# A change to a kernel

A Trainium2 kernel in raw Bass. Each change is traced through the code before it is run; then its result is given, and at the end why.

## The kernel

This version passes the check below. Parts that the changes do not touch are left out, as marked.

~~~python
import math
from contextlib import ExitStack
import concourse.bass as bass
import concourse.mybir as mybir
P = 128
D = 128
J = 4
V = 2
KEPT = 50
AV = 2
R = 4
CH = P * J
# ... lines 13 to 20 left out
SKIP = 1 << 20
# ... lines 22 to 33 left out
REC_KEY, REC_OTHER, REC_ID, REC_WEIGHT, REC = 0, 1, 2, 3, 4
class Shapes:
    def __init__(self, n_nodes, n_edges):
        self.N, self.E = n_nodes, n_edges
# ... lines 38 to 46 left out
        self.T = self.echunks * J
# ... lines 48 to 67 left out
    counts = counts or [n] * len(phases)
# ... lines 69 to 78 left out
class Chain:
    def __init__(self, eng, sem, per):
        self.eng, self.sem, self.per = eng, sem, per
        self.base, self.n = 0, 0
    def step(self, c):
        self.base, self.n = c * self.per, 0
    def link(self, ins):
        ins.then_inc(self.sem, 1)
        self.n += 1
        assert self.n <= self.per
        self.eng.wait_ge(self.sem, self.base + self.n)
class Stage:
    def __init__(self, nc, name):
        self.nc, self.name, self.stack, self.sems = nc, name, ExitStack(), []
# ... lines 93 to 99 left out
    def sb(self, name, shape, dt=F32):
        return self.stack.enter_context(self.nc.sbuf_tensor(f"{self.name}_{name}", shape, dt))
    def ps(self, name, shape, dt=F32):
        return self.stack.enter_context(self.nc.psum_tensor(f"{self.name}_{name}", shape, dt))
    def sem(self, name):
        s = self.nc.alloc_semaphore(f"{self.name}_{name}")
        self.sems.append(s)
        return s
    def run(self):
        return self.nc.Block()
# ... lines 110 to 140 left out
            def _(dve):
                dve.wait_ge(made, 15)
                nc.vector.tensor_copy(k.ident16[:], k.ident[:]).then_inc(seen, 1)
                dve.wait_ge(seen, 1)
class SortState:
    def __init__(self, stack, nc, s, name):
        def sb(x, shape, dt=F32):
            return stack.enter_context(nc.sbuf_tensor(f"{name}_{x}", shape, dt))
        self.key, self.high, self.low = (sb(x, [P, 2 * P]) for x in ("key", "high", "low"))
        self.recs = sb("recs", [P, 2 * P, REC])
        self.iota = sb("iota", [P, HI], F16)
        self.starts = sb("starts", [P, HALVES * LO])
class KeyCounts:
    def __init__(self, nc, st, k, s, hold, key, other, weight, rec):
        self.nc, self.k, self.s, self.hold = nc, k, s, hold
        self.key, self.other, self.weight, self.rec = key, other, weight, rec
# ... lines 157 to 167 left out
        self.psT = [st.ps(f"psT{i}", [P, 2 * P]) for i in range(2)]
        self.count = st.ps("count", [P, HALVES * LO])
        (self.loaded, self.cleared, self.chain, self.split, self.turned, self.taken, self.iotas, self.hot, self.counted,
         self.totals, self.offsets, self.started, self.padded, self.pad_sent) = (
            st.sem(x) for x in ("loaded", "cleared", "chain", "split", "turned", "taken", "iotas", "hot", "counted",
                                "totals", "offsets", "started", "padded", "pad_sent"))
        self.n_loads = 3 * ((1 if self.halves[0][1] else 0) + (1 if self.halves[1][1] else 0) + (1 if self.rem else 0))
    def sp_load(self, sp):
# ... lines 176 to 178 left out
        for a, src in ((0, self.key), (1, self.other)):
# ... lines 180 to 211 left out
    def dve_split(self, dve):
        nc, hold, asf = self.nc, self.hold, self.asf
# ... lines 214 to 247 left out
    def dve_starts(self, dve):
        nc = self.nc
        dve.wait_ge(self.counted, self.s.tiles)
        count = self.count[:].rearrange("p (b l) -> p b l", b=HALVES)
# ... lines 252 to 269 left out
        last = nc.tensor.matmul(count[:, b * LO:(b + 1) * LO], high[:, b * P:(b + 1) * P], low, start=False, stop=False,
                                skip_group_check=True)
# ... lines 272 to 275 left out
class KeyPlaces:
    def __init__(self, nc, st, k, s, hold, key, rec):
        self.nc, self.k, self.s, self.hold, self.key, self.rec = nc, k, s, hold, key, rec
        self.hot_hi, self.hot_lo = st.sb("hot_hi", [P, R, HI], BF16), st.sb("hot_lo", [P, R, LO], BF16)
        self.table, self.hotT = st.sb("table", [P, R, HALVES * LO]), st.sb("hotT", [P, R, HI])
        self.keys, self.last_keys = st.sb("keys", [P, R, 2 * P], I32), st.sb("last_keys", [P, 2 * P], I32)
# ... lines 282 to 284 left out
        self.count = st.ps("count", [P, HALVES * LO])
# ... lines 286 to 297 left out
    def sp_last_keys(self, sp):
        nc, s, first = self.nc, self.s, (self.pairs - 1) * 2 * P
# ... lines 300 to 346 left out
    def pe_update(self, pe, c, u, q):
# ... lines 348 to 354 left out
        add_counts(nc, self.count, self.hot_hi[:, w, :], self.hot_lo[:, w, :]).then_inc(self.updated, 1)
# ... lines 356 to 363 left out
    def act_copies(self, act, c, u, q):
# ... lines 365 to 367 left out
        nc.scalar.copy(self.table[:, w, :], self.count[:]).then_inc(self.copied, 1)
        act.wait_ge(self.hotT_ps, t + 1)
        nc.scalar.copy(self.hotT[:, w, :], self.psH[q][:]).then_inc(self.hotT_sb, 1)
def place_edges(nc, k, s, hold, key, rec):
    with Stage(nc, f"place_{key.tensor.name}") as st:
        places = KeyPlaces(nc, st, k, s, hold, key, rec)
        with st.run() as block:
            @block.sync
            def _(sp):
                places.sp_last_keys(sp)
                each(sp, places.pairs, lambda c, u: places.sp_keys(sp, c, u), R)
            @block.gpsimd
            def _(pool):
                places.pool_clear(pool)
                places.pool_send(pool)
            @block.vector
            def _(dve):
                each_phases(dve, places.pairs, [(2, lambda c, u: places.dve_place(dve, c, u)), (0, lambda c, u: places.dve_hot(dve, c, u)),
                                                (1, lambda c, u: places.dve_look(dve, c, u))], R)
            @block.tensor
            def _(pe):
                places.pe_seed(pe)
                each_phases(pe, places.pairs, [(0, lambda c, u: places.pe_update(pe, c, u, 0)), (1, lambda c, u: places.pe_look(pe, c, u, 1)),
                                               (0, lambda c, u: places.pe_update(pe, c, u, 1)), (0, lambda c, u: places.pe_look(pe, c, u, 0))], R)
            @block.scalar
            def _(act):
                def copies(c, u):
# ... lines 395 to 481 stand in the diff
            return stack.enter_context(nc.sbuf_tensor(name, shape, dt))
        self.ident, self.ident16 = sb("ident", [P, P]), sb("ident16", [P, P], BF16)
        self.ones = sb("ones", [P, P])
        self.lower, self.strict = sb("lower", [P, P]), sb("strict", [P, P])
        self.shift, self.unshift = sb("shift", [P, P]), sb("unshift", [P, P])
        self.e_first = sb("e_first", [P, 1])
        self.eps_col, self.half_col = sb("eps_col", [P, 1]), sb("half_col", [P, 1])
class Plan:
    def __init__(self, stack, nc, s, name):
        def sb(n, shape, dt=F32):
            return stack.enter_context(nc.sbuf_tensor(f"{name}_{n}", shape, dt))
        T = s.T
        self.name = name
        self.key, self.other, self.edge = sb("key", [P, T], U32), sb("other", [P, T], U32), sb("edge", [P, T], U32)
        self.last = sb("last", [P, T], U32)
        self.weight = sb("weight", [P, T])
        self.same = sb("same", [P, T])
        self.first = sb("first", [P, T])
        self.count, self.inv = sb("count", [P, T]), sb("inv", [P, T])
        self.carry = sb("carry", [P, P])
        self.cont, self.through = sb("cont", [P, 1]), sb("through", [P, 1])
# ... lines 503 to 511 left out
    for u, sem in enumerate(sems):
        eng.wait_ge(sem, -(-(n - u) // len(sems)) * 16 * per)
class Norm:
    def __init__(self, nc, st, k):
# ... lines 516 to 519 left out
        self.scale = st.sb("ln_scale", [P, R, J])
        self.bias = st.sb("ln_bias", [P, R, J])
        self.halves, self.moments, self.roots, self.coefs = (st.sem("ln_halves"), st.sem("ln_moments"),
# ... lines 523 to 546 left out
    def act_apply(self, act, h, x, c, u):
        act.wait_ge(self.coefs, c + 1)
        for j in range(J):
            last = self.nc.scalar.activation(h[:, j, :], x[:, j, :], ACT.Relu, bias=self.bias[:, u, j:j + 1],
                                             scale=self.scale[:, u, j:j + 1])
# ... lines 552 to 564 left out
def first_norm(nc, k, s, x, H, hold, key, other, weight, rec):
    X = 2 * R
    with Stage(nc, "norm0") as st:
# ... lines 568 to 573 left out
        counts = KeyCounts(nc, st, k, s, hold, key, other, weight, rec)
        n = s.chunks
        assert n * 2 == s.tiles
        with st.run() as block:
            @block.sync
            def _(sp):
# ... lines 580 to 583 left out
                def store(c, u):
                    sp.wait_ge(h_done, c + 1)
                    sp.dma_start(rows(H, c), h[:, u % R]).then_inc(hs[u % R], 16)
# ... lines 587 to 590 left out
            def _(pool):
                counts.pool_clear(pool)
            @block.vector
            def _(dve):
# ... lines 595 to 601 left out
                def coefs(c, u):
# ... lines 603 to 609 left out
            def _(act):
                def root(c, u):
                    norm.act_root(act, c, u % R)
                def apply(c, u):
                    sent(act, hs, c, u % R)
                    norm.act_apply(act, h[:, u % R], xin[:, u], c, u % R).then_inc(h_done, 1)
                each_phases(act, n, [(1, root), (2, apply)], X)
            @block.tensor
            def _(pe):
                counts.pe_turn(pe)
                each(pe, s.tiles, lambda t, u: counts.pe_count(pe, t, u), R)
                counts.pe_starts(pe)
def column(v):
# ... lines 623 to 629 stand in the diff
        add_chain, step = st.sem("add_chain"), st.sem("step")
# ... lines 631 to 636 stand in the diff
        psY = [st.ps(f"psY{i}", [P, CH]) for i in range(2)]
        hl, ys = ([st.sem(f"{v}{i}") for i in range(R)] for v in ("hl", "ys"))
        H_ps, H_sb, Y_ps, Y_sb = (st.sem(v) for v in ("H_ps", "H_sb", "Y_ps", "Y_sb"))
        n, quads, m = s.echunks, s.tiles // R, s.chunks
        assert s.tiles % R == 0 and quads <= n and m * 2 == s.tiles
# ... lines 642 to 647 stand in the diff
                    sp.dma_start(h[:, u], rows(H, c)).then_inc(hl[u], 16)
                def store(c, u):
                    sp.wait_ge(Y_sb, c + 1)
                    sp.dma_start(rows(Y, c), y[:, u]).then_inc(ys[u], 16)
                each_phases(sp, m, [load, (4, store)], R)
                counts.sp_end(sp)
# ... lines 654 to 663 left out
                    nc.scalar.copy(y[:, u].rearrange("p j d -> p (j d)"), psY[u % 2][:]).then_inc(Y_sb, 1)
                each_phases(act, m, [(1, take_turned), (2, take)], R)
# ... lines 666 to 672 stand in the diff
                    for q in range(J):
                        gather_rows(pool, got_rows[:, c % R, q, :], H, plan.other[:, c * J + q:c * J + q + 1], bound, got[c % R])
            @block.vector
            def _(dve):
# ... lines 677 to 682 stand in the diff
                    ch.step(c)
                    for q in range(J):
                        ch.link(nc.vector.scalar_tensor_tensor(
                            edges[:, bass.ds((c * J + q + 1) * D, D)], edges[:, bass.ds((c * J + q) * D, D)],
                            plan.same[:, bass.ds(c * J + q, 1)], got_rows[:, u, q, :], ALU.mult, ALU.add))
                def hot(c, u):
                    for q in range(R):
                        counts.dve_hot(dve, c * R + q, q)
                each_pair(dve, [(0, hot, quads), (0, add, n)])
                counts.dve_starts(dve)
                dve.wait_ge(carried, 1)
                nc.vector.tensor_copy(carry[:], psC[:]).then_inc(fetched, 1)
# ... lines 695 to 700 stand in the diff
                        counts.pe_count(pe, c * 2 + q, u % 2 * 2 + q)
                def turn(c, u):
                    landed(pe, hl, c, u)
                    after(pe, H_sb, c - 1)
                    for j in range(J):
                        last = nc.tensor.transpose(psH[u % 2][:, j * P:(j + 1) * P], h[:, u, j, :], k.ident[:])
                    last.then_inc(H_ps, 1)
                def product(c, u):
                    pe.wait_ge(H_sb, c + 1)
                    after(pe, Y_sb, c - 1)
                    rows_product(nc, psY[u % 2], hT[:, u % 2], mix.w, mix.ones, mix.bias[:].rearrange("p j d -> p (j d)")).then_inc(Y_ps, 1)
                each_phases(pe, m, [(0, count), (1, turn), (2, product)], R)
                counts.pe_starts(pe)
                pe.wait_ge(add_chain, n * J)
                nc.tensor.matmul(psC[:], plan.carry[:], edges[:, s.T * D:], start=True, stop=True).then_inc(carried, 1)
def split_bias(nc, dve, done, whole, rest, parts):
    n = 0
    for i in range(3):
        row0 = slice(32 * i, 32 * i + 1)
        nc.vector.tensor_copy(parts[:, 1, :], whole[:] if i == 0 else rest[:]).then_inc(done, 1)
# ... lines 721 to 723 left out
        nc.vector.tensor_tensor(rest[:], whole[:] if i == 0 else rest[:], parts[:, 1, :], ALU.subtract).then_inc(done, 1)
# ... lines 725 to 727 left out
def attend(nc, k, s, plan, L0, H, Y, edges, carry):
    A = 16
    G = 4
    with Stage(nc, "attend") as st:
# ... lines 732 to 734 left out
        mean, diag = st.sb("mean", [P, G, D]), st.sb("diag", [P, G, D])
        weight = st.sb("weight", [P, s.T])
# ... lines 737 to 740 left out
        top, total, inv = (st.sb(x, [P, 2 * G, HEADS]) for x in ("top", "total", "inv"))
# ... lines 742 to 746 left out
        psT = [st.ps(f"psT{i}", [P, 2 * D]) for i in range(2)]
# ... lines 748 to 770 left out
        with st.run() as block:
            @block.sync
            def _(sp):
                for dst, src in ((wqv[:, 0:D], L0["wq"][:, :]), (wqv[:, D:2 * D], L0["wv"][:, :]), (wk[:], L0["wk"][:, :]),
                                 (wo[:], L0["wo"][:, :])):
                    sp.dma_start(dst, src).then_inc(weights, 16)
                sp.wait_ge(blank, 3)
                for i in range(3):
                    for a, name in enumerate(("bq", "bv", "bk", "bo")):
                        sp.dma_start(bias[32 * i:32 * i + 1, a * D:(a + 1) * D], row(L0[name])).then_inc(biases, 16)
# ... lines 781 to 889 left out
            def _(pe):
# ... lines 891 to 908 left out
                def mix(t, u):
# ... lines 910 to 929 left out
def node_moments(nc, k, s, Y, U, g1, be1, scale, offset, hold, key, rec):
    with Stage(nc, "moments") as st:
# ... lines 932 to 934 left out
        gain, shift, std = st.sb("gain", [P, 1]), st.sb("shift", [P, 1]), st.sb("std", [P, 1])
        places = KeyPlaces(nc, st, k, s, hold, key, rec)
        psT = [st.ps(f"psT{i}", [P, CH]) for i in range(2)]
        weights, T_ps, T_sb, stat, moments, root, chain = (
            st.sem(x) for x in ("weights", "T_ps", "T_sb", "stat", "moments", "root", "chain"))
# ... lines 940 to 943 left out
        with st.run() as block:
            @block.sync
            def _(sp):
                sp.dma_start(gain[:], column(g1)).then_inc(weights, 16)
                sp.dma_start(shift[:], column(be1)).then_inc(weights, 16)
                places.sp_last_keys(sp)
                def load(c, u):
                    after(sp, T_ps, c - R + 1)
                    sp.dma_start(y[:, u], rows(Y, c)).then_inc(yl[u], 16)
                def store(c, u):
                    sp.wait_ge(T_sb, c + 1)
                    sp.dma_start(U[bass.ds(c * P, P), :], turned[:, u, :]).then_inc(us[u], 16)
# ... lines 956 to 958 left out
            def _(pool):
                places.pool_clear(pool)
                places.pool_send(pool)
# ... lines 962 to 976 left out
            def _(act):
                def take(c, u):
                    act.wait_ge(stat, c + 1)
                    sent(act, us, c, u)
                    nc.scalar.copy(turned[:, u, :], psT[u % 2][:]).then_inc(T_sb, 1)
                each_phases(act, n, [(0, lambda c, u: places.act_copies(act, c, u, 0)), (2, take),
                                     (0, lambda c, u: places.act_copies(act, c, u, 1))], R)
                act.wait_ge(moments, 1)
                nc.scalar.activation(std[:], mv[:, 1:2], ACT.Sqrt, bias=k.eps_col[:]).then_inc(root, 1)
            @block.vector
            def _(dve):
                def measure(c, u):
                    dve.wait_ge(T_ps, c + 1)
                    out = stats[:].rearrange("p c x -> p (c x)")[:, bass.ds(c * 6, 6)]
                    real = psT[u % 2][:]
                    if isinstance(c, int) and c == n - 1:
                        real = real.rearrange("f (j p) -> f j p", j=J)[:, :, 0:s.tp]
                    nc.vector.bn_stats(out, real).then_inc(stat, 1)
                each_phases(dve, n, [(2, lambda c, u: places.dve_place(dve, c, u)), (0, lambda c, u: places.dve_hot(dve, c, u)),
                                     (1, measure), (1, lambda c, u: places.dve_look(dve, c, u))], R)
                dve.wait_ge(stat, n)
                nc.vector.bn_aggr(mv[:], stats[:].rearrange("p c x -> p (c x)")).then_inc(moments, 1)
# ... lines 999 to 1005 stand in the diff
        t = st.sb("t", [P, R, CH])
        g = st.sb("g", [P, 2, M, CH])
# ... lines 1008 to 1010 left out
        gain, shift, std = st.sb("gain", [P, 1]), st.sb("shift", [P, 1]), st.sb("std", [P, 1])
        stats, mv = st.sb("stats", [P, s.chunks, 6]), st.sb("mv", [P, 2])
        psG = [st.ps(f"psG{i}", [P, CH]) for i in range(M)]
        psU = [st.ps(f"psU{i}", [P, CH]) for i in range(2)]
# ... lines 1015 to 1017 left out
        T_sb, G_ps, G_sb, U_ps, U_sb, stat, moments, root, chain = (
            st.sem(x) for x in ("T_sb", "G_ps", "G_sb", "U_ps", "U_sb", "stat", "moments", "root", "chain"))
# ... lines 1020 to 1025 stand in the diff
        with st.run() as block:
            @block.gpsimd
# ... lines 1028 to 1034 stand in the diff
                    for v in range(AV):
                        gather_rows(pool, attr_rows[:, t % R, v, :], attr, plan.edge[:, t * AV + v:t * AV + v + 1], bound,
# ... lines 1037 to 1042 stand in the diff
                                     (gain[:], column(L0["g2"])), (shift[:], column(L0["be2"]))):
                        sp.dma_start(dst, src).then_inc(weights, 16)
                def load(c, u):
                    after(sp, T_sb, c - R + 1)
                    sp.dma_start(y[:, u, :], U[bass.ds(c * P, P), :]).then_inc(yl[u], 16)
                def store(c, u):
                    sp.wait_ge(U_sb, c + 1)
                    sp.dma_start(U[bass.ds(c * P, P), :], u_sb[:, u, :]).then_inc(us[u], 16)
                def keep(c, u):
                    landed(sp, attr_got, c, u, AV)
                    sp.dma_start(attr_sorted[bass.ds(c * P, P), :].rearrange("p (v g) -> p v g", v=AV),
                                 attr_rows[:, u]).then_inc(attr_kept[u], 16)
                each_phases(sp, n, [(0, load), (2, keep), (3, store)], R)
                for t in range(n, pairs):
                    keep(t, t % R)
                all_landed(sp, attr_kept, pairs)
# ... lines 1059 to 1066 stand in the diff
                        nc.tensor.matmul(psG[m][:], w1[:, m * P:(m + 1) * P], t[:, u, :], start=True, stop=True).then_inc(G_ps, 1)
                def down(c, u):
                    after(pe, U_sb, c - 1)
# ... lines 1070 to 1075 left out
            def _(act):
                act.wait_ge(weights, 16 * 6)
                def turn(c, u):
                    landed(act, yl, c, u)
                    after(act, U_sb, c - R + 1)
                    nc.scalar.activation(t[:, u, :], y[:, u, :], ACT.Identity, bias=offset[:], scale=scale[:]).then_inc(T_sb, 1)
                def step(c, u):
# ... lines 1083 to 1086 left out
                    if not (isinstance(c, int) and c == n - 1):
                        turn(c + 1, (u + 1) % R)
                turn(0, 0)
                each(act, n, step, R)
                act.wait_ge(moments, 1)
# ... lines 1092 to 1097 stand in the diff
                    sent(dve, us, c, u)
                    nc.vector.scalar_tensor_tensor(u_sb[:, u, :], psU[u % 2][:], b2[:], t[:, u, :], ALU.add, ALU.add).then_inc(U_sb, 1)
                    dve.wait_ge(U_sb, c + 1)
                    out = stats[:].rearrange("p c x -> p (c x)")[:, bass.ds(c * 6, 6)]
                    real = u_sb[:, u, :]
                    if isinstance(c, int) and c == n - 1:
                        real = real.rearrange("f (j p) -> f j p", j=J)[:, :, 0:s.tp]
                    nc.vector.bn_stats(out, real).then_inc(stat, 1)
# ... lines 1106 to 1110 left out
def gather_rows(pool, dst, table, idx, bound, sem):
# ... lines 1112 to 1114 left out
def scatter_rows(pool, table, src, idx, bound, sem):
    pool.indirect_dma_start(out=table, out_offset=bass.IndirectOffsetOnAxis(ap=idx, axis=0),
                            in_=src, in_offset=None, bounds_check=bound, oob_is_err=False).then_inc(sem, 16)
class HeadMix:
    def __init__(self, stack, nc):
        self.w = stack.enter_context(nc.sbuf_tensor("mix_w", [P, D], F32))
        self.bias = stack.enter_context(nc.sbuf_tensor("mix_bias", [P, J, D], BF16))
        self.ones = stack.enter_context(nc.sbuf_tensor("mix_ones", [P, P], BF16))
def shared_rows(nc, k, L0, L1, L3, shift_rows, still_rows, mix):
    with Stage(nc, "shared") as st:
# ... lines 1125 to 1134 left out
        ps = st.ps("ps", [P, D])
        loaded, logs, done, product, made = (st.sem(v) for v in ("loaded", "logs", "done", "product", "made"))
        with st.run() as block:
            @block.sync
            def _(sp):
                sp.dma_start(w[:], L3["lin_w"][:, :]).then_inc(loaded, 16)
                sp.dma_start(b1[:], column(L3["lin2_b"])).then_inc(loaded, 16)
                with nc.allow_non_contiguous_dma("a bias to all partitions"):
                    sp.dma_start(b2[:], row(L3["lin_b"]).broadcast_to([P, D])).then_inc(loaded, 16)
                    sp.dma_start(shift_rows[:], row(L1["b2"]).broadcast_to([P, D])).then_inc(loaded, 16)
                for dst, src in ((wv_sb, L0["wv"][:, :]), (wo_sb, L0["wo"][:, :]), (bv_sb, column(L0["bv"]))):
                    sp.dma_start(dst[:], src).then_inc(weights, 16)
                sp.wait_ge(blank, 4)
                for i in range(3):
                    sp.dma_start(bo_sb[32 * i:32 * i + 1, :], row(L0["bo"])).then_inc(weights, 16)
                sp.wait_ge(loaded, 64)
            @block.gpsimd
            def _(pool):
                pool.memset(bo_sb[:], 0.0).then_inc(blank, 1)
                pool.memset(bv_cols[:], 0.0).then_inc(blank, 1)
                pool.memset(parts[:], 0.0).then_inc(blank, 1)
                pool.memset(mix.ones[:], 1.0).then_inc(blank, 1)
                pool.iota(headi[:], [[-1, D]], base=D, channel_multiplier=1).then_inc(prep, 1)
            @block.scalar
            def _(act):
                act.wait_ge(loaded, 64)
                nc.scalar.activation(mag[:], b1[:], ACT.Abs).then_inc(logs, 1)
                act.wait_ge(logs, 1)
                nc.scalar.activation(dec[:], mag[:], ACT.Exp, scale=-1.0).then_inc(logs, 1)
                act.wait_ge(logs, 2)
                nc.scalar.activation(log[:], dec[:], ACT.Ln, bias=k.half_col[:], scale=0.5).then_inc(logs, 1)
# ... lines 1166 to 1207 left out
def second_norm(nc, k, s, x, U, XH, shift_rows, scale2, offset2):
    with Stage(nc, "norm1") as st:
# ... lines 1210 to 1217 left out
        with st.run() as block:
# ... lines 1219 to 1261 left out
            def _(dve):
# ... lines 1263 to 1268 left out
                def coefs(c, u):
# ... lines 1270 to 1276 left out
class LayerWeights:
    def __init__(self, stack, nc):
        def sb(x, shape):
            return stack.enter_context(nc.sbuf_tensor(f"layer_{x}", shape, F32))
        self.w1, self.w2, self.b1, self.eps1 = sb("w1", [P, D]), sb("w2", [P, D]), sb("b1", [P, 1]), sb("eps1", [P, 1])
def in_ring(f):
    return lambda c, u: f(c, u % R)
def edge_messages(nc, k, s, plan, L1, XH, H, out, own, edges, carry, still_rows, layer):
    E = 4
    with Stage(nc, "edge1") as st:
# ... lines 1287 to 1295 left out
        psS, psD, psM, psR, psT, psA = (st.ps(v, [P, CH]) for v in ("psS", "psD", "psM", "psR", "psT", "psA"))
        psB = [st.ps(f"psB{i}", [P, CH]) for i in range(2)]
        got, kept = ([st.sem(f"{v}{i}") for i in range(E)] for v in ("got", "kept"))
        weights, tick, e_turned, S_sb, D_sb, M_ps, M_sb, R_ps, chain, zeroed, carried, taken = (
# ... lines 1300 to 1480 left out
        last = nc.vector.scalar_tensor_tensor(into[:, j, :], carry[:], plan.first[:, bass.ds(c * J + j, 1)],
                                              edges[:, bass.ds((c * J + j + 1) * D, D)], ALU.mult, ALU.add)
# ... lines 1483 to 1493 left out
        psT, psA, psB = ([st.ps(f"{v}{i}", [P, CH]) for i in range(2)] for v in ("psT", "psA", "psB"))
# ... lines 1495 to 1511 left out
            def _(pool):
                bound = pool.to_reg(s.N - 1)
                for c in range(n):
                    pool.wait_ge(h_done, c + 1)
                    pool.sem_inc(tick, 1)
                    for j in range(J):
                        scatter_rows(pool, H, h2[:, c % R, j, :], plan.last[:, c * J + j:c * J + j + 1], bound, put[c % R])
                all_landed(pool, put, n, J)
# ... lines 1520 to 1580 left out
    def __init__(self, st):
        self.junk, self.scaled = st.sb("f_junk", [P, V, D]), st.sb("f_scaled", [P, V, D])
        self.dot, self.x2, self.prod, self.be, self.share = (
            st.sb(f"f_{v}", [P, V]) for v in ("dot", "x2", "prod", "be", "share"))
        self.den, self.cut, self.inv, self.al, self.al2, self.be2 = (
            st.sb(f"f_{v}", [P, V]) for v in ("den", "cut", "inv", "al", "al2", "be2"))
# ... lines 1587 to 1591 left out
    same, m2 = lanes_at(plan.same, t), lanes_at(norms, t)
# ... lines 1593 to 1608 left out
        last = nc.vector.tensor_scalar(b.scaled[:, v, :], m(v), b.be2[:, v:v + 1], None, ALU.mult)
# ... lines 1610 to 1612 left out
        last = nc.vector.scalar_tensor_tensor(out(v), state(v), b.al2[:, v:v + 1], b.scaled[:, v, :], ALU.mult, ALU.add)
    return last
class Lanes:
    def __init__(self, s, edges, late, state):
        self.n = s.T // V
        self.edges, self.late, self.state = edges, late, state
# ... lines 1619 to 1638 left out
        prod, den, cut, inv, part = (st.sb(v, [P, J]) for v in ("prod", "den", "cut", "inv", "part"))
# ... lines 1640 to 1649 left out
        tick, sq_done, dot_done, chain, coef, tmp_done, m_done, norm_done = (
            st.sem(v) for v in ("tick", "sq_done", "dot_done", "chain", "coef", "tmp_done", "m_done", "norm_done"))
# ... lines 1652 to 1656 left out
            def _(sp):
                for c in range(chunks):
                    landed(sp, got, c, c % G, 2 * J)
                    sp.dma_start(rows(own, c), got_rows[:, c % G, 1]).then_inc(kept[c % G], 16)
                all_landed(sp, kept, chunks)
# ... lines 1662 to 1795 left out
    T = s.T
# ... lines 1797 to 1816 left out
        xy, prod, less, den, capped, inv, part = (
            st.sb(v, [P, B]) for v in ("xy", "prod", "less", "den", "capped", "inv", "part"))
        al, be = st.sb("al", [P, 2, B]), st.sb("be", [P, 2, B])
        xin, y = st.sb("xin", [P, 2, J, D]), st.sb("y", [P, 2, J, D])
        psC, psF = st.ps("psC", [P, D]), st.ps("psF", [P, 1])
# ... lines 1822 to 1831 left out
        sq_done, dot_done, chain, coef, tmp_done, res_done = (
            st.sem(v) for v in ("sq_done", "dot_done", "chain", "coef", "tmp_done", "res_done"))
# ... lines 1834 to 1879 left out
            def _(pool):
                bound = pool.to_reg(s.N - 1)
                for i, c in enumerate(order):
                    pool.wait_ge(y_done, i + 1)
                    pool.sem_inc(tick, 1)
                    for j, (v, t) in enumerate(lanes.tiles(c)):
                        scatter_rows(pool, out, y[:, i % 2, j, :], plan.last[:, v * n + t:v * n + t + 1], bound, put[i % 2])
                all_landed(pool, put, len(order), J)
# ... lines 1888 to 1898 left out
                            def link(ins):
                                ins.then_inc(slow_chain, 1)
                                count[0] += 1
                                dve.wait_ge(slow_chain, r * whole + t * per + (1 + count[0]))
# ... lines 1903 to 2127 left out
    def __init__(self, nc, st, k, b, ring):
        self.nc, self.b, self.k, self.ring = nc, b, k, ring
        self.v, self.mag, self.dec, self.log = (st.sb(x, [P, ring, CH]) for x in ("ssp_v", "ssp_mag", "ssp_dec", "ssp_log"))
        self.taken, self.a, self.e, self.logged, self.used = (
            st.sem(x) for x in ("ssp_taken", "ssp_a", "ssp_e", "ssp_logged", "ssp_used"))
# ... lines 2133 to 2148 left out
class LastWeights:
    def __init__(self, stack, nc):
        def sb(x, shape, dt=F32):
            return stack.enter_context(nc.sbuf_tensor(f"last_{x}", shape, dt))
        self.w1, self.w2, self.b1 = sb("w1", [P, D]), sb("w2", [P, D]), sb("b1", [P, 1])
        self.wide16, self.ones16 = sb("wide16", [P, J, D], BF16), sb("ones16", [P, P], BF16)
def filter_messages(nc, k, s, plan, L3, attr_sorted, out, edges, carry, still_rows, ends):
    T = s.T
    with Stage(nc, "edge3") as st:
        rows_in = st.sb("rows", [P, R, J, D])
        moved, hin = st.sb("moved", [P, R, J, D]), st.sb("hin", [P, R, J, D])
        attr_in = st.sb("attr", [P, R, J, D])
# ... lines 2161 to 2165 left out
        vlog, scale = st.sb("vlog", [P, J]), st.sb("scale", [P, 2, J])
# ... lines 2167 to 2178 left out
        chain, zeroed, carried, taken, turns, cos_done, sin_done, shift_ps, shifted, stepped = (
            st.sem(v) for v in ("chain", "zeroed", "carried", "taken", "turns", "cos_done", "sin_done", "shift_ps", "shifted", "stepped"))
# ... lines 2181 to 2184 left out
        with st.run() as block:
# ... lines 2186 to 2219 left out
            def _(act):
# ... lines 2221 to 2256 left out
                def apply(c, u):
                    act.wait_ge(bias_done, c + 1)
                    after(act, H_ps, c - R + 1)
                    for j in range(J):
                        last = nc.scalar.activation(hin[:, u, j, :], moved[:, u, j, :], ACT.Relu, bias=cut_bias[:, u, j:j + 1],
                                                    scale=cut_scale[:, u, j:j + 1])
# ... lines 2263 to 2386 left out
def last_update(nc, k, s, plan, stream, out, edges, carry, ends):
    with Stage(nc, "update3") as st:
# ... lines 2389 to 2393 left out
        psT, psA, psB = ([st.ps(f"{v}{i}", [P, CH]) for i in range(2)] for v in ("psT", "psA", "psB"))
# ... lines 2395 to 2398 left out
        with st.run() as block:
            @block.sync
            def _(sp):
                def load(c, u):
                    after(sp, y_done, c - R + 1)
                    sp.dma_start(xin[:, u], tile_rows(stream, s, c)).then_inc(xl[u], 16)
                each(sp, n, load, R)
            @block.gpsimd
            def _(pool):
                bound = pool.to_reg(s.N - 1)
                for c in range(n):
                    pool.wait_ge(y_done, c + 1)
                    pool.sem_inc(tick, 1)
                    for j in range(J):
                        scatter_rows(pool, out, y[:, c % R, j, :], plan.last[:, c * J + j:c * J + j + 1], bound, put[c % R])
                all_landed(pool, put, n, J)
# ... lines 2415 to 2433 left out
            def _(act):
                act.preload_act_table_set(EXP_LN_SET)
                def take(c, u):
                    act.wait_ge(T_ps, c + 1)
                    after(act, A_ps, c - R + 1)
                    nc.scalar.copy(sT[:, u, :], psT[u % 2][:]).then_inc(T_sb, 1)
# ... lines 2440 to 2463 left out
def program(nc, a, t):
    s = Shapes(a["x"].shape[0], a["src"].shape[0])
    L0 = {n[7:]: v for n, v in a.items() if n.startswith("L0_gnn_")}
    with ExitStack() as stack:
        k = Constants(stack, nc)
        make_constants(nc, k)
        edges = stack.enter_context(nc.sbuf_tensor("edges", [P, (s.T + 1) * D], F32))
        carry = stack.enter_context(nc.sbuf_tensor("carry", [P, D], F32))
        coefs = [stack.enter_context(nc.sbuf_tensor(f"bn_{x}", [P, 1], F32)) for x in ("scale1", "offset1", "scale2", "offset2")]
# ... lines 2473 to 2476 left out
        dst_sort = SortState(turning, nc, s, "dst_sort")
        mix = HeadMix(turning, nc)
        shared_rows(nc, k, L0, L1, L3, shift_rows, still_rows, mix)
        with ExitStack() as inner:
            src_plan = Plan(inner, nc, s, "src")
            with ExitStack() as sorting:
# ... lines 2483 to 2496 stand in the diff
            edge_messages(nc, k, s, dst_plan, L1, t["XH"], t["H"], t["out"], t["own"], edges, carry, still_rows, layer)
            edge_update(nc, k, s, dst_plan, layer, t["H"], t["own"], t["kept"], edges, carry, still_rows)
        with ExitStack() as inner:
            norms = inner.enter_context(nc.sbuf_tensor("norms", [P, s.T], F32))
            lengths = inner.enter_context(nc.sbuf_tensor("lengths", [P, s.T], F32))
            late = inner.enter_context(nc.sbuf_tensor("late", [P, V * (s.T // V - KEPT), D], F32))
            hyperbolic_messages(nc, k, s, dst_plan, t["H"], edges, late, norms, lengths, t["Y"])
            hyperbolic_results(nc, k, s, dst_plan, t["out"], t["kept"], t["stream"], edges, late, norms, lengths, t["Y"])
        ends = LastWeights(stack, nc)
        filter_messages(nc, k, s, dst_plan, L3, t["attr"], t["out"], edges, carry, still_rows, ends)
# ... lines 2507 to 2531 left out
~~~

## The check

Each version is built for the chip and then run in the instruction-level simulator with its race detector on. The run must end, and the outputs must be finite and agree with the reference within bounds. A version can fail by a data race, a semaphore race, a deadlock, NaN or inf, wrong values, a read of memory that it has not written, or a refusal by the build. The simulator fills memory that was never written with NaN and refuses most reads of bytes that still belong to an earlier tile. The race detector takes semaphore waits and drains, with what follows from them, as order. Queue order serves between TensorE's matmuls and transposes, except in the row-tile case below; on another engine it does not order a compute instruction's write after an earlier compute instruction's read, whatever the distance. It also counts as data races, when nothing orders them, two engines on one PSUM bank and 32-partition quadrant, reads included; two matmuls from different row tiles of one tiling mode into one bank and quadrant; and two Pool instructions in which different Q7 cores both read or both write the same 16 partitions, the cores being counted from each operand's start partition. A wait on an engine's compute instruction covers its earlier compute instructions. Most reads of SBUF or PSUM bytes last written under another tensor's name are refused, padding included.

## Change 1, to the kernel above

~~~diff
--- before.py
+++ after.py
@@ -395,87 +395,82 @@
                     places.act_copies(act, c, u, 0)
                     places.act_copies(act, c, u, 1)
                 each(act, places.pairs, copies, R)
-def edge_plan(nc, k, s, rec, plan):
-    T = s.T
-    with Stage(nc, f"plan_{plan.name}") as st:
-        r = st.sb("r", [P, T, REC])
-        keyf = st.sb("keyf", [P, T + 2])
-        tmp = st.sb("tmp", [P, T])
-        real = st.sb("real", [P, T])
-        lastf = st.sb("lastf", [P, T])
-        ones = st.sb("ones", [P, T])
-        diag = st.sb("diag", [P, P])
-        cc = st.sb("cc", [P, 1])
-        psE = st.ps("psE", [P, 8])
-        psB = st.ps("psB", [P, P])
-        loaded, chain = st.sem("loaded"), st.sem("chain")
-        keys, ends, first, firsts = st.sem("keys"), st.sem("ends"), st.sem("first"), st.sem("firsts")
-        counts, carried = st.sem("counts"), st.sem("carried")
-        ones_made = st.sem("ones_made")
-        with st.run() as block:
-            @block.sync
-            def _(sp):
-                sp.dma_start(r[:], rec[:, :].rearrange("(p t) r -> p t r", p=P)).then_inc(loaded, 16)
-                sp.wait_ge(loaded, 16)
-            @block.gpsimd
-            def _(pool):
-                pool.memset(ones[:], 1.0).then_inc(ones_made, 1)
-            @block.vector
-            def _(dve):
-                ch = Chain(dve, chain, 99)
-                key = keyf[:, 1:T + 1]
-                dve.wait_ge(loaded, 16)
-                nc.vector.tensor_copy(key, r[:, :, REC_KEY]).then_inc(keys, 1)
-                nc.vector.tensor_copy(plan.other[:], r[:, :, REC_OTHER])
-                nc.vector.tensor_copy(plan.edge[:], r[:, :, REC_ID])
-                nc.vector.tensor_copy(plan.weight[:], r[:, :, REC_WEIGHT])
-                dve.wait_ge(keys, 1)
-                nc.vector.tensor_scalar(diag[:], k.ident[:], keyf[:, 1:2], None, ALU.mult).then_inc(first, 1)
-                dve.wait_ge(ends, 1)
-                nc.vector.tensor_tensor(keyf[:, 0:1], psE[:, 0:1], k.e_first[:], ALU.subtract)
-                ch.link(nc.vector.tensor_copy(keyf[:, T + 1:T + 2], psE[:, 1:2]))
-                nc.vector.tensor_tensor(plan.same[:], key, keyf[:, 0:T], ALU.is_equal)
-                nc.vector.tensor_tensor(lastf[:], key, keyf[:, 2:T + 2], ALU.not_equal)
-                nc.vector.tensor_scalar(real[:], key, float(s.N), None, ALU.is_lt)
-                nc.vector.tensor_scalar(plan.first[:], key, keyf[:, 1:2], None, ALU.is_equal)
-                ch.link(nc.vector.tensor_tensor(tmp[:], key, key, ALU.bypass))
-                ch.link(nc.vector.tensor_tensor(lastf[:], lastf[:], real[:], ALU.mult))
-                nc.vector.tensor_copy(plan.cont[:], plan.same[:, 0:1])
-                ch.link(nc.vector.tensor_tensor(tmp[:], key, real[:], ALU.mult))
-                ch.link(nc.vector.tensor_copy(plan.key[:], tmp[:]))
-                ch.link(nc.vector.tensor_scalar(tmp[:], lastf[:], -float(SKIP), float(SKIP), ALU.mult, ALU.add))
-                ch.link(nc.vector.tensor_tensor(lastf[:], lastf[:], key, ALU.mult))
-                ch.link(nc.vector.tensor_tensor(plan.last[:], tmp[:], lastf[:], ALU.add))
-                ch.link(nc.vector.memset(plan.same[:, 0:1], 1.0))
-                dve.wait_ge(firsts, 1)
-                ch.link(nc.vector.scalar_tensor_tensor(plan.carry[:], psB[:], keyf[:, T:T + 1], k.strict[:],
-                                                       ALU.is_equal, ALU.mult))
-                dve.wait_ge(ones_made, 1)
-                ch.link(nc.vector.tensor_tensor_scan(plan.count[:], plan.same[:], ones[:], 0.0, ALU.mult, ALU.add))
-                nc.vector.tensor_copy(tmp[:, 0:1], plan.count[:, T - 1:T]).then_inc(counts, 1)
-                dve.wait_ge(carried, 1)
-                ch.link(nc.vector.tensor_copy(cc[:], psE[:, 2:3]))
-                ch.link(nc.vector.scalar_tensor_tensor(plan.count[:], plan.first[:], cc[:], plan.count[:],
-                                                       ALU.mult, ALU.add))
-                ch.link(nc.vector.reciprocal(plan.inv[:], plan.count[:]))
-                L = T // V
-                for v in range(V):
-                    goes_on = plan.cont[:] if v == 0 else plan.same[:, v * L:v * L + 1]
-                    ch.link(nc.vector.tensor_tensor(tmp[:, 1:2], keyf[:, v * L + 1:v * L + 2], keyf[:, v * L + KEPT + 1:v * L + KEPT + 2], ALU.is_equal))
-                    ch.link(nc.vector.tensor_tensor(tmp[:, 1:2], tmp[:, 1:2], goes_on, ALU.mult))
-                    into = plan.through[:] if v == 0 else tmp[:, 1:2]
-                    ch.link(nc.vector.tensor_tensor(into, tmp[:, 1:2], real[:, v * L:v * L + 1], ALU.mult))
-                    if v:
-                        ch.link(nc.vector.tensor_tensor(plan.through[:], plan.through[:], tmp[:, 1:2], ALU.add))
-            @block.tensor
-            def _(pe):
-                pe.wait_ge(keys, 1)
-                nc.tensor.matmul(psE[:, 0:1], k.shift[:], keyf[:, T:T + 1], start=True, stop=True)
-                nc.tensor.matmul(psE[:, 1:2], k.unshift[:], keyf[:, 1:2], start=True, stop=True).then_inc(ends, 1)
-                pe.wait_ge(first, 1)
-                nc.tensor.matmul(psB[:], k.ones[:], diag[:], start=True, stop=True).then_inc(firsts, 1)
-                pe.wait_ge(counts, 1)
-                nc.tensor.matmul(psE[:, 2:3], plan.carry[:], tmp[:, 0:1], start=True, stop=True).then_inc(carried, 1)
+class PlanMaker:
+    def __init__(self, nc, st, k, s, rec, plan, psE, psB):
+        self.nc, self.k, self.s, self.rec, self.plan, self.psE, self.psB = nc, k, s, rec, plan, psE, psB
+        T = s.T
+        self.r = st.sb("plan_r", [P, T, REC])
+        self.keyf = st.sb("plan_keyf", [P, T + 2])
+        self.tmp, self.real, self.lastf, self.ones = (st.sb(f"plan_{x}", [P, T]) for x in ("tmp", "real", "lastf", "ones"))
+        self.diag, self.cc = st.sb("plan_diag", [P, P]), st.sb("plan_cc", [P, 1])
+        (self.loaded, self.chain, self.numbers, self.keys, self.ends, self.first, self.firsts, self.counts, self.carried,
+         self.ones_made) = (st.sem(f"plan_{x}") for x in ("loaded", "chain", "numbers", "keys", "ends", "first", "firsts", "counts",
+                                                          "carried", "ones_made"))
+    def sp_load(self, sp):
+        sp.dma_start(self.r[:], self.rec[:, :].rearrange("(p t) r -> p t r", p=P)).then_inc(self.loaded, 16)
+    def pool_ones(self, pool):
+        pool.memset(self.ones[:], 1.0).then_inc(self.ones_made, 1)
+    def dve_numbers(self, dve):
+        nc, plan, r, T = self.nc, self.plan, self.r, self.s.T
+        dve.wait_ge(self.loaded, 16)
+        nc.vector.tensor_copy(plan.other[:], r[:, :, REC_OTHER]).then_inc(self.numbers, 1)
+        nc.vector.tensor_copy(plan.edge[:], r[:, :, REC_ID]).then_inc(self.numbers, 1)
+        nc.vector.tensor_copy(self.keyf[:, 1:T + 1], r[:, :, REC_KEY]).then_inc(self.keys, 1)
+        nc.vector.tensor_copy(plan.weight[:], r[:, :, REC_WEIGHT]).then_inc(self.numbers, 1)
+    def dve_make(self, dve):
+        nc, k, s, plan, T = self.nc, self.k, self.s, self.plan, self.s.T
+        keyf, tmp, real, lastf, ones, diag, cc, psE, psB = (self.keyf, self.tmp, self.real, self.lastf, self.ones, self.diag, self.cc,
+                                                            self.psE, self.psB)
+        ch = Chain(dve, self.chain, 99)
+        key = keyf[:, 1:T + 1]
+        dve.wait_ge(self.keys, 1)
+        nc.vector.tensor_scalar(diag[:], k.ident[:], keyf[:, 1:2], None, ALU.mult).then_inc(self.first, 1)
+        dve.wait_ge(self.ends, 1)
+        nc.vector.tensor_tensor(keyf[:, 0:1], psE[:, 0:1], k.e_first[:], ALU.subtract)
+        ch.link(nc.vector.tensor_copy(keyf[:, T + 1:T + 2], psE[:, 1:2]))
+        nc.vector.tensor_tensor(plan.same[:], key, keyf[:, 0:T], ALU.is_equal)
+        nc.vector.tensor_tensor(lastf[:], key, keyf[:, 2:T + 2], ALU.not_equal)
+        nc.vector.tensor_scalar(real[:], key, float(s.N), None, ALU.is_lt)
+        nc.vector.tensor_scalar(plan.first[:], key, keyf[:, 1:2], None, ALU.is_equal)
+        ch.link(nc.vector.tensor_tensor(tmp[:], key, key, ALU.bypass))
+        ch.link(nc.vector.tensor_tensor(lastf[:], lastf[:], real[:], ALU.mult))
+        nc.vector.tensor_copy(plan.cont[:], plan.same[:, 0:1])
+        ch.link(nc.vector.tensor_tensor(tmp[:], key, real[:], ALU.mult))
+        ch.link(nc.vector.tensor_copy(plan.key[:], tmp[:]))
+        ch.link(nc.vector.tensor_scalar(tmp[:], lastf[:], -float(SKIP), float(SKIP), ALU.mult, ALU.add))
+        ch.link(nc.vector.tensor_tensor(lastf[:], lastf[:], key, ALU.mult))
+        ch.link(nc.vector.tensor_tensor(plan.last[:], tmp[:], lastf[:], ALU.add))
+        ch.link(nc.vector.memset(plan.same[:, 0:1], 1.0))
+        dve.wait_ge(self.firsts, 1)
+        ch.link(nc.vector.scalar_tensor_tensor(plan.carry[:], psB, keyf[:, T:T + 1], k.strict[:],
+                                               ALU.is_equal, ALU.mult))
+        dve.wait_ge(self.ones_made, 1)
+        ch.link(nc.vector.tensor_tensor_scan(plan.count[:], plan.same[:], ones[:], 0.0, ALU.mult, ALU.add))
+        nc.vector.tensor_copy(tmp[:, 0:1], plan.count[:, T - 1:T]).then_inc(self.counts, 1)
+        dve.wait_ge(self.carried, 1)
+        ch.link(nc.vector.tensor_copy(cc[:], psE[:, 2:3]))
+        ch.link(nc.vector.scalar_tensor_tensor(plan.count[:], plan.first[:], cc[:], plan.count[:],
+                                               ALU.mult, ALU.add))
+        ch.link(nc.vector.reciprocal(plan.inv[:], plan.count[:]))
+        L = T // V
+        for v in range(V):
+            goes_on = plan.cont[:] if v == 0 else plan.same[:, v * L:v * L + 1]
+            ch.link(nc.vector.tensor_tensor(tmp[:, 1:2], keyf[:, v * L + 1:v * L + 2], keyf[:, v * L + KEPT + 1:v * L + KEPT + 2], ALU.is_equal))
+            ch.link(nc.vector.tensor_tensor(tmp[:, 1:2], tmp[:, 1:2], goes_on, ALU.mult))
+            into = plan.through[:] if v == 0 else tmp[:, 1:2]
+            ch.link(nc.vector.tensor_tensor(into, tmp[:, 1:2], real[:, v * L:v * L + 1], ALU.mult))
+            if v:
+                ch.link(nc.vector.tensor_tensor(plan.through[:], plan.through[:], tmp[:, 1:2], ALU.add))
+    def pe_ends(self, pe):
+        nc, k, T = self.nc, self.k, self.s.T
+        pe.wait_ge(self.keys, 1)
+        nc.tensor.matmul(self.psE[:, 0:1], k.shift[:], self.keyf[:, T:T + 1], start=True, stop=True)
+        nc.tensor.matmul(self.psE[:, 1:2], k.unshift[:], self.keyf[:, 1:2], start=True, stop=True).then_inc(self.ends, 1)
+        pe.wait_ge(self.first, 1)
+        nc.tensor.matmul(self.psB, k.ones[:], self.diag[:], start=True, stop=True).then_inc(self.firsts, 1)
+    def pe_carried(self, pe):
+        pe.wait_ge(self.counts, 1)
+        self.nc.tensor.matmul(self.psE[:, 2:3], self.plan.carry[:], self.tmp[:, 0:1], start=True, stop=True).then_inc(self.carried, 1)
 class Constants:
     def __init__(self, stack, nc):
         def sb(name, shape, dt=F32):
@@ -623,7 +618,7 @@
     return v.rearrange("(p a) -> p a", a=1)
 def row(v):
     return v.rearrange("(a p) -> a p", a=1)
-def sum_neighbours(nc, k, s, plan, H, Y, mix, edges, carry, hold, key, other, weight, rec):
+def sum_neighbours(nc, k, s, sorted_rec, plan, H, Y, mix, edges, carry, hold, key, other, weight, rec):
     with Stage(nc, "sum0") as st:
         got_rows = st.sb("rows", [P, R, J, D])
         psC = st.ps("psC", [P, D])
@@ -631,6 +626,7 @@
         zeroed, carried, fetched = st.sem("zeroed"), st.sem("carried"), st.sem("fetched")
         got = [st.sem(f"got{i}") for i in range(R)]
         counts = KeyCounts(nc, st, k, s, hold, key, other, weight, rec)
+        maker = PlanMaker(nc, st, k, s, sorted_rec, plan, counts.psT[0][:, 0:8], psC[:])
         h, y = st.sb("h", [P, R, J, D]), st.sb("y", [P, R, J, D])
         hT = st.sb("hT", [P, 2, CH])
         psH = [st.ps(f"psH{i}", [P, CH]) for i in range(2)]
@@ -642,6 +638,7 @@
         with st.run() as block:
             @block.sync
             def _(sp):
+                maker.sp_load(sp)
                 counts.sp_load(sp)
                 def load(c, u):
                     after(sp, H_ps, c - R + 1)
@@ -666,7 +663,9 @@
             @block.gpsimd
             def _(pool):
                 counts.pool_clear(pool)
+                maker.pool_ones(pool)
                 bound = pool.to_reg(s.NP - 1)
+                pool.wait_ge(maker.numbers, 1)
                 for c in range(n):
                     after(pool, add_chain, (c - R + 1) * J)
                     pool.sem_inc(step, 1)
@@ -677,6 +676,8 @@
                 ch = Chain(dve, add_chain, J)
                 nc.vector.memset(edges[:, 0:D], 0.0).then_inc(zeroed, 1)
                 dve.wait_ge(zeroed, 1)
+                maker.dve_numbers(dve)
+                maker.dve_make(dve)
                 counts.dve_split(dve)
                 def add(c, u):
                     landed(dve, got, c, u, J)
@@ -695,6 +696,8 @@
                 dve.wait_ge(fetched, 1)
             @block.tensor
             def _(pe):
+                maker.pe_ends(pe)
+                maker.pe_carried(pe)
                 counts.pe_turn(pe)
                 def count(c, u):
                     for q in range(2):
@@ -999,7 +1002,7 @@
                 dve.wait_ge(weights, 32)
                 ch = Chain(dve, chain, 99)
                 batch_coefs(nc, dve, root, ch, k, gain, shift, mv[:, 0:1], None, std, scale, offset)
-def node_mlp(nc, k, s, L0, U, plan, attr, attr_sorted, scale, offset, scale2, offset2):
+def node_mlp(nc, k, s, L0, U, sorted_rec, plan, attr, attr_sorted, scale, offset, scale2, offset2):
     M = HID // P
     with Stage(nc, "mlp") as st:
         y = st.sb("y", [P, R, CH])
@@ -1020,6 +1023,7 @@
         attr_rows = st.sb("attr_rows", [P, R, AV, NG])
         attr_got, attr_kept = ([st.sem(f"{x}{i}") for i in range(R)] for x in ("attr_got", "attr_kept"))
         tick = st.sem("tick")
+        maker = PlanMaker(nc, st, k, s, sorted_rec, plan, st.ps("psE", [P, 8])[:], st.ps("psB", [P, P])[:])
         pairs = s.T // AV
         n = s.chunks
         assert pairs >= n
@@ -1028,7 +1032,9 @@
             def _(pool):
                 bound = pool.to_reg(s.E - 1)
                 pool.memset(attr_rows[:], 0.0).then_inc(tick, 1)
+                maker.pool_ones(pool)
                 pool.wait_ge(tick, 1)
+                pool.wait_ge(maker.numbers, 2)
                 for t in range(pairs):
                     sent(pool, attr_kept, t, t % R)
                     pool.sem_inc(tick, 1)
@@ -1037,6 +1043,7 @@
                                     attr_got[t % R])
             @block.sync
             def _(sp):
+                maker.sp_load(sp)
                 with nc.allow_non_contiguous_dma("biases as columns"):
                     for dst, src in ((w1[:], L0["w1"][:, :]), (w2[:], L0["w2"].rearrange("(m p) d -> p m d", p=P)),
                                      (b1[:], L0["b1"].rearrange("(m p) -> p m", p=P)), (b2[:], column(L0["b2"])),
@@ -1059,8 +1066,11 @@
                 all_landed(sp, us, n)
             @block.tensor
             def _(pe):
+                maker.pe_ends(pe)
                 pe.wait_ge(weights, 16 * 6)
                 def up(c, u):
+                    if isinstance(c, int) and c == 1:
+                        maker.pe_carried(pe)
                     pe.wait_ge(T_sb, c + 1)
                     for m in range(M):
                         after(pe, G_sb, M * (c - 1) + m + 1)
@@ -1092,6 +1102,8 @@
                 nc.scalar.activation(std[:], mv[:, 1:2], ACT.Sqrt, bias=k.eps_col[:]).then_inc(root, 1)
             @block.vector
             def _(dve):
+                maker.dve_numbers(dve)
+                maker.dve_make(dve)
                 dve.wait_ge(weights, 16 * 6)
                 def finish(c, u):
                     dve.wait_ge(U_ps, c + 1)
@@ -2483,14 +2495,12 @@
                 src_sort = SortState(sorting, nc, s, "src_sort")
                 first_norm(nc, k, s, a["x"], t["H"], src_sort, a["src"], a["dst"], a["edge_weight"], t["rec_src"])
                 place_edges(nc, k, s, src_sort, a["src"], t["rec_src"])
-            edge_plan(nc, k, s, t["rec_src"], src_plan)
-            sum_neighbours(nc, k, s, src_plan, t["H"], t["Y"], mix, edges, carry, dst_sort, a["dst"], a["src"], a["edge_weight"], t["rec_dst"])
+            sum_neighbours(nc, k, s, t["rec_src"], src_plan, t["H"], t["Y"], mix, edges, carry, dst_sort, a["dst"], a["src"], a["edge_weight"], t["rec_dst"])
             attend(nc, k, s, src_plan, L0, t["H"], t["Y"], edges, carry)
         node_moments(nc, k, s, t["Y"], t["U"], L0["g1"], L0["be1"], coefs[0], coefs[1], dst_sort, a["dst"], t["rec_dst"])
         turning.close()
         dst_plan = Plan(stack, nc, s, "dst")
-        edge_plan(nc, k, s, t["rec_dst"], dst_plan)
-        node_mlp(nc, k, s, L0, t["U"], dst_plan, a["edge_attr_50"], t["attr"], *coefs)
+        node_mlp(nc, k, s, L0, t["U"], t["rec_dst"], dst_plan, a["edge_attr_50"], t["attr"], *coefs)
         second_norm(nc, k, s, a["x"], t["U"], t["XH"], shift_rows, coefs[2], coefs[3])
         with ExitStack() as inner:
             layer = LayerWeights(inner, nc)
~~~

### Trace

1. Hunks in order.
- `edge_plan` becomes `PlanMaker`: same arithmetic, SBUF buffers and semaphores prefixed `plan_`, a new semaphore `numbers`, and `psE`/`psB` passed in.
- `sum_neighbours` gains `sorted_rec` and a maker whose `psE` is `counts.psT[0][:, 0:8]` and whose `psB` is `psC[:]`. SP loads first, Pool makes `ones` and waits `numbers >= 1`, DVE runs both parts before `dve_split`, PE runs both parts before `pe_turn`.
- `node_mlp` gains a maker with two new PSUM tensors. Pool waits `numbers >= 2`, SP loads first, PE runs `pe_ends` first and `pe_carried` in `up` at c == 1, DVE makes the plan before the weights wait.
- `program` drops both `edge_plan` calls.

2. `dve_numbers`. It waits `loaded >= 16`, met by the single DMA of `sp_load`. The copies of `other`, `edge`, key and `weight` follow, with `numbers` going 1, 2 and then 3, and `keys` reaching 1 after the key copy. Does each Pool wait cover what it gathers with? In sum0 the gather index is `plan.other`, whose own increment is 1. In mlp it is `plan.edge`, increment 2. VectorE is strict FIFO and each increment rides on the copy itself, so those values mean those copies.

3. The old SP line `sp.wait_ge(loaded, 16)` is gone. The only reader of `r` is DVE, which waits for the full 16. `rec` is read at the same point relative to the stage that scattered it: `place_edges` ends before sum0 starts, and `node_moments` ends before mlp. `second_norm` came after the plan before and still does. In sum0, `KeyCounts` receives `t["rec_dst"]` while the maker reads `t["rec_src"]`, so a pad write there touches another DRAM tensor.

4. `dve_make`, dependencies. `diag` reads `keyf[:, 1:2]` after `keys >= 1`. After `ends`, `keyf[:, 0:1]` and `keyf[:, T+1:T+2]` are written, and PE read only columns T and 1, so they are disjoint. The link on the second write covers the first. `same`, `lastf`, `real` and `first` precede a linked `tmp` write, which covers them. `cont` reads `same[:, 0:1]`, and several links pass before the memset of that column. The scan writes `count` and is linked, then `tmp[:, 0:1]` carries `counts`. The later `tmp[:, 1:2]` writes avoid the column PE reads. At V = 2 the chain holds about 20 links, under 99. The own semaphore `plan_chain` does not mix with `add_chain`, on which Pool and PE count.

5. PSUM in sum0. Is the view legal? `psT[0]` is [P, 256] fp32 and columns 0:8 lie within it. `psC` is [P, 128], the shape of `psB`. The stage's tensors number psC 1, psT 2, count 1, psH 2 and psY 2: eight, with none added.

6. Bank conflicts in the maker. PE writes `psE[:, 0:1]` and `[:, 1:2]`, then DVE reads them after `ends`. Meanwhile PE may write `psB`, since `first` was incremented before those reads. That needs different banks. If small PSUM tensors were packed tightly, the old `psE` (32 bytes) and `psB` (512 bytes) would have shared a bank with these same two streams and been reported. The passing result of that pair therefore shows a bank each. The next write to the `psE` bank is `pe_carried`, after `counts`; that is incremented by DVE later than both its `psE` reads.

7. Hand-over of `psT[0]`. The last maker access is DVE's `tensor_copy(cc[:], psE[:, 2:3])`, after `carried`. PE then goes straight to `counts.pe_turn`. What keeps its first write to `psT[0]` behind that read? DVE enters `dve_split` only after `dve_make`, whose `cc` copy is linked. Any wait by PE on a `split` increment therefore covers it. The bodies of `pe_turn` and `dve_split` are left out. The printed names (`split`, `asf`, `high`, `low`) suggest that transposed operands are made by DVE first, since keys arrive as integers. A first transpose waiting only for a load would leave this open; the printed lines show no such transpose.

8. Hand-over of `psC`. DVE's read of `psB` is linked before `add` begins. PE writes `psC` only after `pe.wait_ge(add_chain, n * J)`, increments that DVE makes later. The matmul reads `plan.carry` there, written far earlier. Covered.

9. Sum0 progress. DVE needs `loaded` (SP's first instruction), `ends` and `firsts` (PE's first work), `ones_made` and `carried`. `ones_made` follows `counts.pool_clear(pool)`. Could that wait for something DVE makes in `dve_split`? Its body is left out. Its name and its place ahead of everything suggest memsets and iotas, which wait for no DVE work. Pool's wait on `numbers` comes after `pool_ones`, so it cannot hold that memset back. PE's `pe_carried` waits for `counts`, which needs `ones_made` and `firsts` only. ACT waits for `H_ps`, produced later, and SP stores wait for `Y_sb`. No cycle appears.

10. First `add` in sum0: it reads `plan.same`, finished under links, and `got_rows` after `landed`. `edges[:, 0:D]` was zeroed and awaited before the maker. `ch` keeps base c * J, untouched.

11. mlp Pool. The `attr_rows` memset gives `tick` 1, `ones` is another tensor starting at the same partition, so each Q7 core keeps its own partitions. `tick >= 1` is met only by the memset, since `sem_inc` comes later in the loop.

12. mlp PE, c = 0: T_sb >= 1 comes from ACT's `turn(0, 0)` after the weights. The G_sb thresholds are M * (-1) + m + 1, at most 0. At c = 1 `pe_carried` waits `counts`. DVE has by then needed only `ends`, `first`/`firsts` and `ones_made`, so it arrives there without any finish. DVE's `finish` needs `U_ps`, but it stands after `carried`. The visible ACT waits before c = R - 1 do not need U_sb: `after(act, U_sb, c - R + 1)` is at most 0 for c up to 3. So delaying the matmul to c = 1 closes no cycle.

13. Is c ever the integer 1? The guard `isinstance(c, int)` means a rolled loop would skip it, and then `carried` never comes and DVE hangs. `each_phases` and PE's call are left out. Ring depth 4 with thresholds such as `c - R + 1` is consistent with peeled first trips having integer c, and `isinstance(c, int) and c == n - 1` shows a peeled end. This remains an unseen dependence. A middle trip with a register c skips the call, so it is issued at most once.

14. mlp PSUM: M banks for psG, 2 for psU and 2 new ones. With M up to 4 this is at most 8. HID is not printed. The new banks are touched by no other mlp instruction, so interleaving `pe_carried` with `up` and `down` meets no other reader.

15. SBUF growth per stage is 36T + 528 bytes or so. The total cannot be formed. Ten more semaphores per stage stay below the 256 on the core, of which some are reserved, on the printed lists. `plan_` names do not meet `chain`, `weights` or `carried` of the stages.

16. Weighing. No fault follows from a printed line. The riskiest new access is the reuse of `psT[0]` by `pe_turn`, closed by DVE's linked `cc` copy preceding `dve_split`, if the first transpose waits for `split`. Next is the integer test at c == 1. The forecast is that the version passes, with a hang or a data race as the remaining risk.

Verdict before the run: it passes the check (chance of passing: 79 in 100).

### Result

The version passed the check.

## Why change 1 passed

A near version failed with a data race:

~~~text
PsumBankConflict: PSUM bank conflict (core 0): DVE READ(sum0_plan_ps) and the earlier PE WRITE(sum0_plan_ps) both use PSUM bank 3, partitions 0-31, and nothing orders them: the earlier instruction is PE instruction #1590 and engine DVE is only synchronized with PE instructions through #1589.
Prior Instruction I-4256 :  PE Matmult wait:S[sum0_plan_first]>=1 out=[dt.float32@sum0_plan_ps_set:[[136, 128], [1, 128]]] in=[dt.float32@sum0_plan_diag_set:[[128, 128], [1, 128]], dt.float32@ones_set:[[128, 128], [1, 128]]] start_tensor_calc=True stop_tensor_calc=True tile_size=(128, 128) tile_position=(0, 0)  update:S[sum0_plan_firsts]++1
[cut]
~~~

From that version to this one (the hunks that bear on the fault; 2 others are left out):

~~~diff
--- before.py
+++ after.py
@@ -397,6 +397,6 @@
                 each(act, places.pairs, copies, R)
 class PlanMaker:
-    def __init__(self, nc, st, k, s, rec, plan):
-        self.nc, self.k, self.s, self.rec, self.plan = nc, k, s, rec, plan
+    def __init__(self, nc, st, k, s, rec, plan, psE, psB):
+        self.nc, self.k, self.s, self.rec, self.plan, self.psE, self.psB = nc, k, s, rec, plan, psE, psB
         T = s.T
         self.r = st.sb("plan_r", [P, T, REC])
@@ -404,6 +404,4 @@
         self.tmp, self.real, self.lastf, self.ones = (st.sb(f"plan_{x}", [P, T]) for x in ("tmp", "real", "lastf", "ones"))
         self.diag, self.cc = st.sb("plan_diag", [P, P]), st.sb("plan_cc", [P, 1])
-        self.ps = st.ps("plan_ps", [P, P + 8])
-        self.psB, self.psE = self.ps[:, 0:P], self.ps[:, P:P + 8]
         (self.loaded, self.chain, self.numbers, self.keys, self.ends, self.first, self.firsts, self.counts, self.carried,
          self.ones_made) = (st.sem(f"plan_{x}") for x in ("loaded", "chain", "numbers", "keys", "ends", "first", "firsts", "counts",
@@ -624,10 +622,10 @@
     with Stage(nc, "sum0") as st:
         got_rows = st.sb("rows", [P, R, J, D])
+        psC = st.ps("psC", [P, D])
         add_chain, step = st.sem("add_chain"), st.sem("step")
         zeroed, carried, fetched = st.sem("zeroed"), st.sem("carried"), st.sem("fetched")
         got = [st.sem(f"got{i}") for i in range(R)]
         counts = KeyCounts(nc, st, k, s, hold, key, other, weight, rec)
-        maker = PlanMaker(nc, st, k, s, sorted_rec, plan)
-        psC = maker.psB
+        maker = PlanMaker(nc, st, k, s, sorted_rec, plan, counts.psT[0][:, 0:8], psC[:])
         h, y = st.sb("h", [P, R, J, D]), st.sb("y", [P, R, J, D])
         hT = st.sb("hT", [P, 2, CH])
@@ -1026,5 +1024,5 @@
         attr_got, attr_kept = ([st.sem(f"{x}{i}") for i in range(R)] for x in ("attr_got", "attr_kept"))
         tick = st.sem("tick")
-        maker = PlanMaker(nc, st, k, s, sorted_rec, plan)
+        maker = PlanMaker(nc, st, k, s, sorted_rec, plan, st.ps("psE", [P, 8])[:], st.ps("psB", [P, P])[:])
         pairs = s.T // AV
         n = s.chunks
~~~

The place most easily broken is the overlap inside the plan maker. `pe_ends` increments `ends`, waits only for `first`, and writes `psB`. DVE incremented `first` at `diag`, then waits only for `ends` before it reads `psE[:, 0:1]` and `psE[:, 1:2]`. Nothing orders those reads with the `psB` matmul.

The near version cut both views from one tensor, `self.ps = st.ps("plan_ps", [P, P + 8])`. Its message names the matmul that waits for `sum0_plan_first`, PE #1590, while DVE is synchronized only through #1589, likely the `ends` matmul. Both accesses use bank 3, partitions 0-31. The rule comes from the check's statement and from the Trainium skill's page on PSUM: two engines in one bank and quadrant need an order, even at disjoint columns.

Here the constructor takes the two views. Sum0 passes `counts.psT[0][:, 0:8], psC[:]` and mlp passes `psE` and `psB` as two tensors. The semaphores are unchanged, so separate banks are what protects the pair. The old `edge_plan` had the same overlap and was protected by two separate `st.ps` tensors. That sum0's two tensors occupy different banks follows from the clean run, since the allocator is not printed. Chip behaviour of this version: not run.

The trace in hindsight. Step 6 decided it by finding the unordered streams. Its proof, "The passing result of that pair therefore shows a bank each", covers only the old `psE`/`psB`; the sum0 pair `psT[0]`/`psC` was settled by the result.

Step 9 is false in "needs `ones_made` and `firsts` only": `counts` also stands behind `loaded` and `ends`. Step 12 is false in "needed only `ends`, `first`/`firsts` and `ones_made`": DVE also waits for `loaded`, and increments `first` rather than waiting for it. Neither opens a cycle.

Steps 7, 9 and 13 rested on left-out bodies: `pe_turn` with `dve_split`, `pool_clear`, and the phase helper. Step 14 lacked `HID`. The clean run settles those doubts in the simulator: no race was reported, `carried` arrived, and PSUM sufficed.

To carry over. When PSUM scratch is merged or borrowed, check whether a TensorE write to one view can run while VectorE reads the other with only an earlier increment awaited; if so, the views need different banks or quadrants, or the two accesses need an order, since disjoint columns do not help.
